# A change to a kernel

A Trainium2 kernel in Tile. Each change is traced through the code before it is run; then its result is given, and at the end why.

## The inputs

From the reference program:

~~~python
kernel_name = 'mk_conv_seq_d2_conv_nchw128_360a70'
~~~

The reference program's inputs, by name, type and shape:

~~~text
x: float32 [32, 128, 56, 56]
L0_conv_dw_kernel: float32 [128, 1, 7, 7]
L0_conv_dw_bias: float32 [128]
L0_conv_ln_gamma: float32 [128]
L0_conv_ln_beta: float32 [128]
L0_conv_Wg: float32 [128, 8]
L0_conv_bg: float32 [8]
L0_conv_W1: float32 [8, 128, 512]
L0_conv_b1: float32 [8, 512]
L0_conv_W2: float32 [8, 512, 128]
L0_conv_b2: float32 [8, 128]
L0_conv_layer_scale: float32 [128, 1, 1]
L1_conv_conv_w: float32 [64, 128, 3, 3]
L1_conv_bn1_g: float32 [64]
L1_conv_bn1_b: float32 [64]
L1_conv_bn1_m: float32 [64]
L1_conv_bn1_v: float32 [64]
L1_conv_cg1_w: float32 [4, 64, 1, 1]
L1_conv_cg1_b: float32 [4]
L1_conv_cgbn_g: float32 [4]
L1_conv_cgbn_b: float32 [4]
L1_conv_cgbn_m: float32 [4]
L1_conv_cgbn_v: float32 [4]
L1_conv_cg2_w: float32 [64, 4, 1, 1]
L1_conv_cg2_b: float32 [64]
L1_conv_tau: float32 [8, 1, 1]
~~~

## The kernel

This version passes the check below. Parts that the changes do not touch are left out, as marked.

~~~python
from contextlib import ExitStack
import concourse.bass as bass
import concourse.tile as tile
from concourse import mybir
from concourse._compat import with_exitstack
F32 = mybir.dt.float32
I32 = mybir.dt.int32
AF = mybir.ActivationFunctionType
ALU = mybir.AluOpType
AX = mybir.AxisListType
PSUM = bass.MemoryType.PSUM
DRAM = bass.MemoryType.DRAM
C = 128
H = W = 56
RP = 59
XL = 62 * RP + 6
NQ = H * RP
INT0 = 3 * RP + 3
NT = H // 2
E = 8
FF = 512
DD = 64
KF = 29
NPIX = H * W
P8 = 8
NB = H // P8
NP = NB * NB
NCB = NB + 1
PK = P8 * (P8 + 6)
CB = 8
PITCH = 144
BIG = 1.0e30
def interior(ap, h0, nh):
    at = INT0 + h0 * RP
    return ap[:, at : at + nh * RP].rearrange("p (h w) -> p h w", w=RP)[:, :, 0:W]
# ... lines 36 to 38 left out
def conv_seq_kernel(ctx: ExitStack, tc: tile.TileContext, t: dict, out: bass.AP, dbg: dict):
    nc = tc.nc
    NI = t["xp"].shape[0]
    HI = NI // 2
    J = HI * NP
    cap = int(1.25 * (NI * NPIX) / E)
    NSLOT = E * cap
    assert NI % 4 == 0 and cap % 4 == 0
    const = ctx.enter_context(tc.tile_pool(name="const", bufs=1))
    route = ctx.enter_context(tc.tile_pool(name="route", bufs=1))
    route2 = ctx.enter_context(tc.tile_pool(name="route2", bufs=1))
    dram = ctx.enter_context(tc.tile_pool(name="dram", bufs=1, space=DRAM))
    banks = tc.tile_pool(name="psum", bufs=8, space=PSUM)
    psum = banks.__enter__()
    def bank(name):
        return psum.tile([128, 512], F32, tag="bank", name=name)
    def load(pool, name, shape, src, eng=None):
        s = pool.tile(shape, F32, name=name, tag=name)
        (eng or nc.sync).dma_start(out=s, in_=src)
        return s
    ident = load(const, "ident", [128, 128], t["ident"])
    ones = const.tile([128, 128], F32, name="ones")
    nc.vector.memset(ones, 1.0)
    eps6 = const.tile([128, 1], F32, name="eps6")
    nc.vector.memset(eps6, 1.0e-6)
    xf = dram.tile([J * 128, PITCH], F32, name="xf")
    yf = dram.tile([NSLOT + 1, C], F32, name="yf")
    xfv = xf.rearrange("(j p) c -> p j c", p=128)
# ... lines 67 to 71 left out
    with tc.tile_pool(name="a1", bufs=1) as a1, tc.tile_pool(name="a2", bufs=2) as a2, tc.tile_pool(
        name="a3", bufs=3
    ) as a3, tc.tile_pool(name="a4", bufs=4) as a4:
# ... lines 75 to 105 left out
        def block(g, y, lg, t0, n):
# ... lines 107 to 109 left out
            made = {}
# ... lines 111 to 139 left out
            def across():
                made["yT"] = []
                for i0 in range(0, n, 4):
                    ni = min(4, n - i0)
                    pt = bank("pyt")
                    for i in range(ni):
                        nc.tensor.transpose(pt[:, i * 128 : (i + 1) * 128], y[:, t0 + i0 + i, :], ident)
                    yT = a4.tile([C, 512], F32, name="yT")
                    nc.scalar.copy(yT[:, : ni * 128], pt[:, : ni * 128])
                    made["yT"].append(yT)
            if n == 16:
                def logits():
                    pq = bank("plq")
                    for k in range(4):
                        nc.tensor.matmul(
                            pq[32 * k : 32 * (k + 1), :],
                            lhsT=wg,
                            rhs=made["yT"][k],
                            start=True,
                            stop=True,
                            tile_position=(0, 32 * k),
                        )
                    lq = made["lq"] = a2.tile([128, 512], F32, name="lq")
                    nc.scalar.copy(lq, pq)
                def back():
                    pl = bank("pl")
                    for i in range(4):
                        nc.tensor.transpose(
                            pl[:, i * 128 : (i + 1) * 128], made["lq"][:, i * 128 : (i + 1) * 128], ident
                        )
                    nc.vector.tensor_tensor(
                        out=lg[:, t0 : t0 + n, :].rearrange("p (k i) e -> p i k e", i=4),
                        in0=pl.rearrange("p (i k e) -> p i k e", i=4, k=4)[:, :, :, :E],
                        in1=bgB.unsqueeze(1).unsqueeze(1).broadcast_to([128, 4, 4, E]),
                        op=ALU.add,
                    )
            else:
                def logits():
                    pl = made["pl"] = bank("pl")
                    for i in range(n):
                        nc.tensor.matmul(
                            pl[:, i * E : (i + 1) * E],
                            lhsT=made["yT"][i // 4][:, i % 4 * 128 : (i % 4 + 1) * 128],
# ... lines 183 to 186 left out
                def back():
                    nc.vector.tensor_tensor(
                        out=lg[:, t0 : t0 + n, :],
                        in0=made["pl"][:, : n * E].rearrange("p (t e) -> p t e", e=E),
                        in1=bgB.unsqueeze(1).broadcast_to([128, n, E]),
                        op=ALU.add,
                    )
            return [stats, norm, across, logits, back]
        def choose(g, lg):
            cut = slice(g * TG, (g + 1) * TG)
# ... lines 197 to 199 left out
            for r in range(2):
# ... lines 201 to 203 left out
                nc.vector.tensor_reduce(out=top, in_=lg, axis=AX.X, op=ALU.max)
# ... lines 205 to 207 left out
                nc.vector.tensor_tensor(
                    out=cand, in0=cand, in1=revi.unsqueeze(1).broadcast_to(bE), op=ALU.mult
                )
                nc.vector.tensor_reduce(out=first, in_=cand, axis=AX.X, op=ALU.max)
# ... lines 212 to 214 left out
                if r == 0:
                    nc.vector.scalar_tensor_tensor(
# ... lines 217 to 220 left out
                        op0=ALU.mult,
                        op1=ALU.add,
                    )
                tops.append(top)
                hots.append(hot)
# ... lines 226 to 230 left out
            nc.scalar.activation(e1, e1, AF.Exp)
            nc.vector.tensor_scalar(out=e1, in0=e1, scalar1=1.0, scalar2=None, op0=ALU.min)
            nc.vector.tensor_scalar(out=m1, in0=e1, scalar1=1.0, scalar2=None, op0=ALU.add)
            nc.vector.reciprocal(m1, m1)
            nc.vector.tensor_scalar(out=m1, in0=m1, scalar1=0.5, scalar2=1.0, op0=ALU.max, op1=ALU.min)
            nc.vector.tensor_copy(w1, m1)
            nc.vector.tensor_tensor(out=w2, in0=e1, in1=m1, op=ALU.mult)
            nc.vector.tensor_copy(meta[:, :, 2], firsts[0][:, cut])
            nc.scalar.dma_start(out=xfv[:, cut, C:], in_=meta)
            hot = hots[0]
            nc.vector.tensor_tensor(out=hot, in0=hot, in1=hots[1], op=ALU.add)
            nc.vector.tensor_tensor(
# ... lines 243 to 245 left out
                op=ALU.mult,
# ... lines 247 to 249 left out
        def plan(g, y):
            lg = a2.tile([128, TG, E], F32, name="lg")
            at = {}
            t0 = 0
            for b, n in enumerate(sizes):
                for i, phase in enumerate(block(g, y, lg, t0, n)):
                    at.setdefault(b * 3 // 2 + i, []).append(phase)
                t0 += n
            last = max(at)
            at[last + 1] = [lambda: choose(g, lg)]
            return at
        behind = {}
        for g in range(HI // 2):
            y = a2.tile([128, TG, C], F32, name="y")
            for k in range(NS):
                conv(g, k * CB, y)
                for phase in behind.pop(k, []):
                    phase()
            for k in sorted(behind):
                for phase in behind[k]:
                    phase()
            behind = plan(g, y)
        for k in sorted(behind):
            for phase in behind[k]:
                phase()
    banks.__exit__(None, None, None)
    psum_c = tc.tile_pool(name="psum_c", bufs=6, space=PSUM)
    psum = psum_c.__enter__()
    psum_r = tc.tile_pool(name="psum_r", bufs=2, space=PSUM)
# ... lines 279 to 281 left out
    slot1 = route2.tile([128, J], I32, name="slot1")
    slot2 = route2.tile([128, J], I32, name="slot2")
# ... lines 284 to 287 left out
    with tc.tile_pool(name="b1", bufs=1) as b1, tc.tile_pool(name="b2", bufs=2) as b2, tc.tile_pool(
        name="c1", bufs=1
    ) as c1, tc.tile_pool(name="c2", bufs=2) as c2, tc.tile_pool(name="c4", bufs=4) as c4:
        below = load(b1, "below", [128, 128], t["below"])
        order = load(b1, "order", [128, 5, 128], t["order"])
        m_row, m_col, m_below, m_block, m_half = [order[:, i, :] for i in range(5)]
        reset = load(b1, "reset", [128, J], rowbc(t["reset"], 128))
        lane = load(b1, "lane", [128, 1], t["lane"])
        iota = load(b1, "iota", [128, WV], rowbc(t["iota"], 128))
        W1 = load(c1, "W1", [C, E, FF], t["W1"].rearrange("e c f -> c e f"))
# ... lines 298 to 300 left out
        b1t = load(c1, "b1t", [C, E, FF // C], t["b1"].rearrange("(e k) p -> p e k", e=E))
        b2t = load(c1, "b2t", [128, E * C], rowbc(t["b2"].rearrange("e c -> (e c)"), 128))
        lsB = load(c1, "lsB", [C, C], rowbc(t["layer_scale"], C))
        nc.vector.tensor_tensor(
# ... lines 305 to 307 left out
            op=ALU.mult,
        )
        b2v = b2t.rearrange("p (e c) -> p e c", e=E)
        nc.vector.tensor_tensor(out=b2v, in0=b2v, in1=lsB.unsqueeze(1).broadcast_to([128, E, C]), op=ALU.mult)
        zrow = c1.tile([1, C], F32, name="zrow")
        nc.vector.memset(zrow, 0.0)
        nc.sync.dma_start(out=yf[NSLOT : NSLOT + 1, :], in_=zrow)
        blocks = b1.tile([128, U, NC], F32, name="blocks")
        for u in range(U):
            nc.vector.tensor_scalar(
                out=blocks[:, u, :], in0=iota[:, :NC], scalar1=float(-u), scalar2=None, op0=ALU.add
            )
        token = b1.tile([128, WV], F32, name="token")
        nc.vector.tensor_scalar(
            out=token, in0=iota, scalar1=-128.0, scalar2=128.0, op0=ALU.add, op1=ALU.mult
        )
        nc.vector.tensor_scalar(out=token, in0=token, scalar1=lane, scalar2=None, op0=ALU.add)
        def count(op, thr, cnt, name):
            part = b2.tile([128, E], F32, name="part", tag="part")
            for e in range(E):
                junk = b2.tile([128, J], F32, name="junk", tag="junk")
                nc.vector.tensor_scalar(
# ... lines 330 to 335 left out
                    accum_out=part[:, e : e + 1],
# ... lines 337 to 342 left out
        for k in range(1, 25):
            step = 2.0 ** -k
            trial = b2.tile([128, E], F32, name="trial")
            cnt = b2.tile([128, E], F32, name="cnt")
            nc.vector.tensor_scalar(out=trial, in0=thr, scalar1=step, scalar2=None, op0=ALU.add)
            count(ALU.is_ge, trial, cnt, "pcnt")
            nc.vector.tensor_scalar(
                out=cnt, in0=cnt, scalar1=float(cap), scalar2=step, op0=ALU.is_ge, op1=ALU.mult
# ... lines 351 to 353 left out
        count(ALU.is_gt, thr, room, "pgt")
        nc.vector.tensor_scalar(out=room, in0=room, scalar1=-1.0, scalar2=float(cap), op0=ALU.mult, op1=ALU.add)
        HJ = J // 2
        NQB = J // NB
# ... lines 358 to 361 left out
        nc.vector.memset(s1f, float(NSLOT))
        nc.vector.memset(s2f, float(NSLOT))
        def listing(e, ids):
# ... lines 365 to 368 left out
            rows = b2.tile([128, NQB], F32, name="rows")
            base = b2.tile([128, NQB], F32, name="base")
            total = b2.tile([128, 1], F32, name="total")
            bank_ = {}
            steps = []
# ... lines 374 to 380 left out
            steps.append(masks)
            def along(h):
                cut = slice(h * HJ, (h + 1) * HJ)
                bank_["t"], bank_["u"] = rbank("prt"), rbank("pru")
                nc.tensor.matmul(bank_["t"][:, :HJ], lhsT=m_row, rhs=tie[:, cut], start=True, stop=True)
                nc.tensor.matmul(bank_["u"][:, :HJ], lhsT=m_col, rhs=tie[:, cut], start=True, stop=True)
            def along2(h):
                cut = slice(h * HJ, (h + 1) * HJ)
                nc.vector.tensor_tensor_scan(
# ... lines 390 to 393 left out
                    op0=ALU.mult,
# ... lines 395 to 399 left out
            for h in range(2):
                steps.append(lambda h=h: along(h))
                steps.append(lambda h=h: along2(h))
            def sums():
                nc.vector.tensor_copy(rows, incl.rearrange("p (q c) -> p q c", c=NB)[:, :, NB - 1])
                nc.vector.tensor_reduce(out=total, in_=rows, axis=AX.X, op=ALU.add)
            def rowsums():
                pb = bank_["b"] = rbank("prb")
                nc.tensor.matmul(pb[:, :NQB], lhsT=m_block, rhs=rows, start=True, stop=True)
                nc.tensor.matmul(pb[:, 128 : 128 + NQB], lhsT=m_below, rhs=rows, start=True, stop=True)
                nc.tensor.matmul(pb[:, 256:257], lhsT=m_half, rhs=total, start=True, stop=True)
            def ranks():
                pb = bank_["b"]
                nc.vector.tensor_copy(total, pb[:, 256:257])
                nc.vector.tensor_tensor_scan(
                    out=base, data0=onesj[:, :NQB], data1=pb[:, :NQB], initial=total, op0=ALU.mult, op1=ALU.add
                )
                nc.vector.tensor_tensor(out=base, in0=pb[:, 128 : 128 + NQB], in1=base, op=ALU.add)
                rv = rank.rearrange("p (q c) -> p q c", c=NB)
                nc.vector.tensor_tensor(
                    out=rv, in0=rv, in1=base.unsqueeze(2).broadcast_to([128, NQB, NB]), op=ALU.add
                )
            def kept():
                nc.vector.scalar_tensor_tensor(
                    out=tie, in0=rank, scalar=room[:, e : e + 1], in1=tie, op0=ALU.is_lt, op1=ALU.mult
                )
                nc.vector.tensor_tensor(out=keep, in0=keep, in1=tie, op=ALU.add)
            def before():
                nc.vector.tensor_tensor_scan(
                    out=incl, data0=onesj, data1=keep, initial=0.0, op0=ALU.mult, op1=ALU.add
# ... lines 430 to 435 left out
            def starts2():
                pb = bank_["s"]
                nc.vector.tensor_scalar(
                    out=start[:, 0:1], in0=pb[:, :1], scalar1=float(e * cap - NSLOT), scalar2=None, op0=ALU.add
# ... lines 440 to 443 left out
                nc.vector.tensor_scalar(
                    out=start[:, 2:3], in0=start[:, 1:2], scalar1=-1.0, scalar2=128.0, op0=ALU.mult, op1=ALU.add
                )
                nc.vector.tensor_tensor(out=start[:, 3:4], in0=pb[:, :1], in1=start[:, 1:2], op=ALU.subtract)
                nc.vector.tensor_scalar(
                    out=start[:, 3:4], in0=start[:, 3:4], scalar1=1.0 / 128, scalar2=None, op0=ALU.mult
# ... lines 450 to 453 left out
            def shifts():
# ... lines 455 to 457 left out
                nc.vector.scalar_tensor_tensor(
                    out=v[0][:, 128:], in0=rank, scalar=start[:, 2:3], in1=keep, op0=ALU.add, op1=ALU.mult
                )
            steps += [sums, rowsums, ranks, kept, before, starts, starts2, shifts]
            def move(k):
# ... lines 463 to 466 left out
                nc.vector.tensor_tensor(out=mv, in0=a, in1=bit, op=ALU.mult)
# ... lines 468 to 472 left out
            for k in range(nbit):
                steps.append(lambda k=k: move(k))
            val = b2.tile([128, U * 128], F32, name="val")
            hot = b2.tile([128, U, NC], F32, name="hot")
            def values():
                a = v[nbit % 2]
                vl = val[:, :WV]
                nc.vector.scalar_tensor_tensor(
                    out=vl, in0=a, scalar=128.0, in1=token, op0=ALU.mult, op1=ALU.add
                )
                nc.vector.scalar_tensor_tensor(out=vl, in0=a, scalar=0.0, in1=vl, op0=ALU.is_gt, op1=ALU.mult)
# ... lines 484 to 500 left out
            steps += [values, collect, done]
            def slots(r, s):
                if r == 0:
                    nc.vector.scalar_tensor_tensor(
                        out=incl, in0=incl, scalar=start[:, 0:1], in1=keep, op0=ALU.add, op1=ALU.mult
                    )
                nc.vector.scalar_tensor_tensor(
                    out=tie, in0=firsts[r], scalar=float(E - e), in1=incl, op0=ALU.is_equal, op1=ALU.mult
# ... lines 509 to 511 left out
            return steps, late
        def fetch(e, ids, c0):
# ... lines 514 to 517 left out
            pt = bank("pxt")
            for q in range(-(-ns // 128)):
                n = min(128, ns - q * 128)
                nc.gpsimd.indirect_dma_start(
                    out=xg[:n, q, :],
                    out_offset=None,
                    in_=xf,
                    in_offset=bass.IndirectOffsetOnAxis(ap=ids[:n, c0 + q : c0 + q + 1], axis=0),
                )
                nc.tensor.transpose(pt[:, q * 128 : q * 128 + n], xg[:n, q, :C], ident[:n, :n])
            gate = c4.tile([128, 4], F32, name="gate")
            gat2 = c4.tile([128, 4], F32, name="gat2")
            for n, q in spans(ns):
                for to, i, op in ((gate, 0, ALU.is_equal), (gat2, 1, ALU.not_equal)):
                    nc.vector.scalar_tensor_tensor(
                        out=to[:n, q],
                        in0=xg[:n, q, C + 2],
                        scalar=float(E - e),
                        in1=xg[:n, q, C + i],
                        op0=op,
                        op1=ALU.mult,
                    )
                nc.vector.tensor_tensor(out=gate[:n, q], in0=gate[:n, q], in1=gat2[:n, q], op=ALU.add)
            nc.vector.tensor_copy(xT[:, :ns], pt[:, :ns])
            return ns, xT, gate
        def spans(ns):
            full = ns // 128
            return ([(128, slice(0, full))] if full else []) + (
                [(ns % 128, slice(full, full + 1))] if ns % 128 else []
            )
        def expert(e, c0, ns, xT, gate):
            hT = c2.tile([C, FF // C, 512], F32, name="hT")
            for f in range(FF // C):
                ph = bank("ph")
# ... lines 552 to 554 left out
                nc.scalar.activation(hT[:, f, :ns], ph[:, :ns], AF.Gelu, bias=b1t[:, e, f : f + 1])
            py = bank("py")
# ... lines 557 to 568 left out
            for n, q in spans(ns):
# ... lines 570 to 573 left out
                    in1=b2v[:n, e : e + 1, :].broadcast_to([n, nq, C]),
                    op=ALU.add,
                )
                nc.vector.tensor_tensor(
                    out=yo[:n, q],
                    in0=yo[:n, q],
                    in1=gate[:n, q].unsqueeze(2).broadcast_to([n, nq, C]),
                    op=ALU.mult,
                )
                at = row0 + q.start * 128
                nc.sync.dma_start(
                    out=yf[at : at + nq * n, :].rearrange("(q p) c -> p q c", p=n), in_=yo[:n, q]
                )
        def idtile():
            return b2.tile([128, NC], I32, name="ids")
        ids = idtile()
        steps, late = listing(0, ids)
        for s in steps:
            s()
        chunks = list(range(0, NC, 4))
        now = fetch(0, ids, 0)
        for e in range(E):
            todo = late
            if e + 1 < E:
                ids2 = idtile()
                steps, late = listing(e + 1, ids2)
                todo = todo + steps
            per = -(-len(todo) // (len(chunks) - 1))
            for i, c0 in enumerate(chunks):
                if i + 1 < len(chunks):
                    then = fetch(e, ids, chunks[i + 1])
                elif e + 1 < E:
                    then = fetch(e + 1, ids2, 0)
                expert(e, c0, *now)
                now = then
                for s in todo[:per]:
                    s()
                todo = todo[per:]
            if e + 1 < E:
                ids = ids2
        nc.vector.tensor_copy(slot1, s1f)
        nc.vector.tensor_copy(slot2, s2f)
    psum_r.__exit__(None, None, None)
    psum_c.__exit__(None, None, None)
# ... lines 618 to 633 stand in the diff
        nc.vector.tensor_tensor(out=shift, in0=shift, in1=scale, op=ALU.mult)
# ... lines 635 to 645 stand in the diff
    rw = load(d1, "rw", [2 * W, 4 * KF], t["rw"])
# ... lines 647 to 795 stand in the diff
            ftf = feat[:, 8 * g * W : 8 * (g + 1) * W]
            nc.tensor.matmul(pre[:, : 8 * W], lhsT=attn, rhs=ftf, start=True, stop=True)
            nc.tensor.matmul(pim[:, : 8 * W], lhsT=meanw, rhs=ftf, start=True, stop=True)
            sr = d2.tile([128, 8 * W], F32, name="sr")
# ... lines 800 to 884 stand in the diff
    ang = 2 * np.pi * (np.outer(np.arange(H), k) % H) / H
    cos, sin = np.cos(ang), np.sin(ang)
    sin[:, 0] = 0
    sin[:, KF - 1] = 0
    R = np.concatenate([cos, sin], 1)
    alpha = np.tile(np.where((k == 0) | (k == KF - 1), 1.0, 2.0), 2)
    inv = (R * alpha / H).T
    eye = np.eye(2)
    rw = np.kron(eye, R)
    rh = np.einsum("hl,ab->habl", R, eye)
    ih = np.kron(eye, inv)
    iw = np.einsum("kw,ab->kabw", inv / 2, eye)
    blk = np.kron(np.eye(16), np.ones((8, 8)))
    p = np.arange(128)
    ph, pr, ps = p // 64, p // P8 % P8, p % P8
    half, row = ph[:, None] == ph[None, :], pr[:, None] == pr[None, :]
    one = half & (ps[:, None] == 0)
    m_row = (half & row).astype(f)
    m_block = one.astype(f)
    order = np.stack(
        [
            m_row,
            (half & row & (ps[:, None] < ps[None, :])).astype(f) - m_row,
            (one & (pr[:, None] < pr[None, :])).astype(f) - m_block,
            m_block,
            ((ph[:, None] < ph[None, :]) & (ps[:, None] == 0)).astype(f),
        ],
        1,
    )
    return {
        "ident": np.eye(128, dtype=f),
        "below": (p[:, None] < p[None, :]).astype(f),
        "order": order,
        "lane": p.astype(f)[:, None],
        "revi": (E - np.arange(E)).astype(f),
        "neg": ((blk - 1) * BIG).astype(f),
        "meanw": (blk / 8).astype(f),
        "eye2": np.tile(np.eye(DD), (2, 1)).astype(f),
        "rw": rw.astype(f),
        "rh": rh.reshape(2 * H, 4 * KF).astype(f),
        "ih": ih.astype(f),
        "iw": iw.reshape(4 * KF, 2 * W).astype(f),
    }
def layouts(np, v):
    f = np.float32
    x = np.asarray(v["x"])
    L0 = {k[8:]: np.asarray(a) for k, a in v.items() if k.startswith("L0_conv_")}
    L1 = {k[8:]: np.asarray(a) for k, a in v.items() if k.startswith("L1_conv_")}
    n = x.shape[0]
    xp = np.zeros((n, C, XL), f)
    xp[:, :, : 62 * RP].reshape(n, C, 62, RP)[:, :, 3 : 3 + H, 3 : 3 + W] = x
    big = np.zeros((n, C, NCB * P8, 3 + W + 3), f)
    big[:, :, 3 : 3 + H, 3 : 3 + W] = x
    x8 = np.zeros((n // 4, C // CB, P8, P8 + 6, CB, 2, 2, NCB, NB), f)
    for w in range(P8 + 6):
        cols = big[:, :, :, w : w + W : P8].reshape(2, n // 4, 2, C // CB, CB, NCB, P8, NB)
        x8[:, :, :, w] = cols.transpose(1, 3, 6, 4, 0, 2, 5, 7)
    taps = L0["dw_kernel"].reshape(C // CB, CB, 7, 7)
    wt = np.zeros((C // CB, P8, P8 + 6, CB, 2, P8, P8), f)
    for b in range(2):
        for r in range(P8):
            for ro in range(P8):
                dy = P8 * b + r - ro
                if 0 <= dy < 7:
# ... lines 949 to 962 stand in the diff
        "wt": wt.reshape(C // CB, PK, CB, 2, P8 * P8),
        "iota": np.arange(128 + n // 2 * NP, dtype=f),
        "reset": np.tile((np.arange(NB) > 0).astype(f), n // 2 * NB),
        "dw_bias": L0["dw_bias"],
        "ln_gamma": L0["ln_gamma"],
        "ln_beta": L0["ln_beta"],
        "Wg": np.concatenate([L0["Wg"], np.zeros((C, 32 - E), f)], 1),
        "bg": L0["bg"],
        "W1": L0["W1"],
        "b1": L0["b1"].reshape(E * FF // C, C),
        "W2": L0["W2"],
        "b2": L0["b2"],
# ... lines 975 to 982 stand in the diff
    }
def kernel(**inputs):
    import numpy as _np
    import concourse.bacc as _bacc
    import concourse.tile as _tile
    from concourse import mybir as _mybir
    from concourse.bass_utils import run_bass_kernel_spmd as _run
    nc = _bacc.Bacc("TRN2", target_bir_lowering=False, num_devices=1)
    arrays, t = {}, {}
    for name, a in {**layouts(_np, inputs), **constants(_np)}.items():
        a = _np.ascontiguousarray(a)
        arrays[f"in_{name}_dram"] = a
        t[name] = nc.dram_tensor(
            f"in_{name}_dram", a.shape, _mybir.dt.from_np(a.dtype), kind="ExternalInput"
        ).ap()
    shape = tuple(_np.asarray(inputs["x"]).shape)
    out = nc.dram_tensor("out_0_dram", shape, F32, kind="ExternalOutput").ap()
    with _tile.TileContext(nc) as tc:
        conv_seq_kernel(tc, t, out, {})
    r = _run(nc, [arrays], core_ids=[0])
    return r.results[0]["out_0_dram"]
~~~

## The check

Each version is built for the chip and then run in the instruction-level simulator with its race detector on. The run must end, and the outputs must be finite and agree with the reference within bounds. A version can fail by a data race, a semaphore race, a deadlock, NaN or inf, wrong values, a read of memory that it has not written, or a refusal by the build. The simulator fills memory that was never written with NaN and refuses most reads of bytes that still belong to an earlier tile. Tile gives a tile its slot at its first write; tiles of one tag take their slots in the order in which the code first writes them, while other ready work may be reordered; a deadlock over slots is found when the kernel is built. The race detector takes semaphore waits and drains, with what follows from them, as order. Queue order serves between TensorE's matmuls and transposes, except in the row-tile case below; on another engine it does not order a compute instruction's write after an earlier compute instruction's read, whatever the distance. It also counts as data races, when nothing orders them, two engines on one PSUM bank and 32-partition quadrant, reads included; two matmuls from different row tiles of one tiling mode into one bank and quadrant; and two Pool instructions in which different Q7 cores both read or both write the same 16 partitions, the cores being counted from each operand's start partition. A wait on an engine's compute instruction covers its earlier compute instructions. Most reads of SBUF or PSUM bytes last written under another tensor's name are refused, padding included.

## Change 1, to the kernel above

~~~diff
--- before.py
+++ after.py
@@ -618,16 +618,19 @@
     rkey.__exit__(None, None, None)
     d1 = ctx.enter_context(tc.tile_pool(name="d1", bufs=1))
     d2 = ctx.enter_context(tc.tile_pool(name="d2", bufs=2))
+    d3 = ctx.enter_context(tc.tile_pool(name="d3", bufs=3))
     d4 = ctx.enter_context(tc.tile_pool(name="d4", bufs=4))
-    psum = ctx.enter_context(tc.tile_pool(name="psum_d", bufs=7, space=PSUM))
+    ring = ctx.enter_context(tc.tile_pool(name="ring", bufs=5))
+    psum = ctx.enter_context(tc.tile_pool(name="psum_d", bufs=5, space=PSUM))
+    psumf = ctx.enter_context(tc.tile_pool(name="psum_f", bufs=2, space=PSUM))
     psum1 = ctx.enter_context(tc.tile_pool(name="psum_g", bufs=1, space=PSUM))
     eps5 = d1.tile([128, 1], F32, name="eps5")
     nc.vector.memset(eps5, 1.0e-5)
-    def batchnorm(name, n):
-        p = load(d1, name, [n, 5], t[name])
-        scale = d1.tile([n, 1], F32, name=name + "_scale")
-        shift = d1.tile([n, 1], F32, name=name + "_shift")
-        nc.scalar.activation(scale, p[:, 0:1], AF.Sqrt, bias=eps5[:n])
+    def batchnorm(name):
+        p = load(d1, name, [128, 5], t[name])
+        scale = d1.tile([128, 1], F32, name=name + "_scale")
+        shift = d1.tile([128, 1], F32, name=name + "_shift")
+        nc.scalar.activation(scale, p[:, 0:1], AF.Sqrt, bias=eps5)
         nc.vector.reciprocal(scale, scale)
         nc.vector.tensor_tensor(out=scale, in0=scale, in1=p[:, 1:2], op=ALU.mult)
         nc.vector.tensor_tensor(out=shift, in0=p[:, 4:5], in1=p[:, 3:4], op=ALU.subtract)
@@ -635,11 +638,11 @@
         nc.vector.tensor_tensor(out=shift, in0=shift, in1=p[:, 2:3], op=ALU.add)
         return scale, shift
     cw = load(d1, "cw", [C, 9, DD], t["conv_w"])
-    bsc, bsh = batchnorm("bn1", 128)
-    g1 = load(d1, "g1", [128, 8], t["cg1"])
-    g2 = load(d1, "g2", [8, 128], t["cg2"])
+    bsc, bsh = batchnorm("bn1")
+    g1 = load(d1, "g1", [128, 32], t["cg1"])
+    g2 = load(d1, "g2", [128, 128], t["cg2"])
     g2b = load(d1, "g2b", [128, 1], t["cg2_b"])
-    gsc, gbi = batchnorm("cgbn", 8)
+    gsc, gbi = batchnorm("cgbn")
     tau = load(d1, "tau", [128, 1], t["tau"])
     neg = load(d1, "neg", [128, 128], t["neg"])
     meanw = load(d1, "meanw", [128, 128], t["meanw"])
@@ -647,149 +650,164 @@
     rh = load(d1, "rh", [2 * H, 4 * KF], t["rh"])
     ih = load(d1, "ih", [4 * KF, 2 * H], t["ih"])
     iw = load(d1, "iw", [4 * KF, 2 * W], t["iw"])
-    def layer1_input(pr):
-        xps = []
+    NRB = NI // 2 * NB
+    rows = {}
+    def gather(r):
+        if r >= NRB:
+            return
+        xs = d3.tile([128, NB, C], F32, name="xs")
+        nc.sync.dma_start(out=xs, in_=xfv[:, r * NB : (r + 1) * NB, :C])
+        ys = []
+        for s in (slot1, slot2):
+            y = d4.tile([128, NB, C], F32, name="y")
+            for m in range(NB):
+                nc.gpsimd.indirect_dma_start(
+                    out=y[:, m, :],
+                    out_offset=None,
+                    in_=yf,
+                    in_offset=bass.IndirectOffsetOnAxis(ap=s[:, r * NB + m : r * NB + m + 1], axis=0),
+                )
+            ys.append(y)
+        rows[r] = xs, ys
+    def total(r):
+        if r >= NRB:
+            return
+        xs, ys = rows[r]
+        for y in ys:
+            nc.vector.tensor_tensor(out=xs, in0=xs, in1=y, op=ALU.add)
+    def place(r, xps):
+        xs, rb = rows.pop(r)[0], r % NB
+        for m0 in range(0, NB, 4):
+            nm = min(4, NB - m0)
+            pt = bank("pxs")
+            for m in range(nm):
+                nc.tensor.transpose(pt[:, m * 128 : (m + 1) * 128], xs[:, m0 + m, :], ident)
+            pv = pt[:, : nm * 128].rearrange("p (m i r s) -> p i r m s", m=nm, i=2, r=P8)
+            for i in range(2):
+                px = interior(xps[i], rb * P8, P8)[:, :, m0 * P8 : (m0 + nm) * P8]
+                px = px.rearrange("p r (m s) -> p r m s", m=nm)
+                nc.vector.tensor_tensor(out=px, in0=px, in1=pv[:, i], op=ALU.add)
+    def front(pr, xps, feat):
         for i in range(2):
-            xp = d4.tile([C, XL], F32, name="xp")
-            nc.sync.dma_start(out=xp, in_=t["xp"][pr + i * HI])
-            xps.append(xp)
-        def step(rb):
-            j0 = pr * NP + rb * NB
-            xs = d2.tile([128, NB, C], F32, name="xs")
-            nc.sync.dma_start(out=xs, in_=xfv[:, j0 : j0 + NB, :C])
-            for s in (slot1, slot2):
-                y = d4.tile([128, NB, C], F32, name="y")
-                for m in range(NB):
-                    nc.gpsimd.indirect_dma_start(
-                        out=y[:, m, :],
-                        out_offset=None,
-                        in_=yf,
-                        in_offset=bass.IndirectOffsetOnAxis(ap=s[:, j0 + m : j0 + m + 1], axis=0),
+            nc.sync.dma_start(out=xps[i], in_=t["xp"][pr + i * HI])
+        def feed(rb):
+            r = pr * NB + rb
+            place(r, xps)
+            total(r + 1)
+            gather(r + 3)
+        def taps(pf, g, k0):
+            for k in range(k0, k0 + 3):
+                o = ((k // 3) * 3 + 8 * g) * RP + (k % 3) * 3
+                for i in range(2):
+                    nc.tensor.matmul(
+                        pf[i * DD : (i + 1) * DD, : 8 * W],
+                        lhsT=cw[:, k, :],
+                        rhs=xps[i][:, o : o + 8 * RP].rearrange("p (h w) -> p h w", w=RP)[:, :, :W],
+                        start=(k == 0),
+                        stop=(k == 8),
                     )
-                nc.vector.tensor_tensor(out=xs, in0=xs, in1=y, op=ALU.add)
-            for m0 in range(0, NB, 4):
-                nm = min(4, NB - m0)
-                pt = bank("pxs")
-                for m in range(nm):
-                    nc.tensor.transpose(pt[:, m * 128 : (m + 1) * 128], xs[:, m0 + m, :], ident)
-                pv = pt[:, : nm * 128].rearrange("p (m i r s) -> p i r m s", m=nm, i=2, r=P8)
-                for i in range(2):
-                    px = interior(xps[i], rb * P8, P8)[:, :, m0 * P8 : (m0 + nm) * P8]
-                    px = px.rearrange("p r (m s) -> p r m s", m=nm)
-                    nc.vector.tensor_tensor(out=px, in0=px, in1=pv[:, i], op=ALU.add)
-        return xps, [lambda rb=rb: step(rb) for rb in range(NB)]
-    following = layer1_input(0)
-    def ahead():
-        if following[1]:
-            following[1].pop(0)()
-    while following[1]:
-        ahead()
-    def across(src, n, to, copy):
-        for i0 in range(0, n, 4):
+            if k0 == 6:
+                nc.scalar.activation(
+                    feat[:, 8 * g * W : 8 * (g + 1) * W], pf[:, : 8 * W], AF.Gelu, scale=bsc, bias=bsh
+                )
+        feed(0)
+        yield NB * 64
+        for g in range(NB):
+            if g + 1 < NB:
+                feed(g + 1)
+                yield NB * 64
+            pf = psumf.tile([128, 512], F32, name="pf")
+            for k0 in (0, 3, 6):
+                taps(pf, g, k0)
+                yield 3 * 8 * W
+    dve, act = nc.vector.tensor_copy, nc.scalar.copy
+    K2 = 2 * KF
+    def transform(src, n, m, by, to, copy, more=None):
+        M = by.shape[1]
+        def turn(i0):
             ni = min(4, n - i0)
             pt = bank("pt")
             for i in range(ni):
-                s = src(i0 + i)
-                m = to.shape[0]
-                nc.tensor.transpose(pt[:m, i * 128 : (i + 1) * 128], s, ident)
-            copy(
-                to[:, i0 : i0 + ni, :].rearrange("p i c -> p (i c)"),
-                pt[: to.shape[0], : ni * 128],
-            )
-            yield i0
-    def along(frm, i0, n, by, to, copy):
-        ni = min(4, n - i0)
-        M = by.shape[1]
-        pm = bank("pm")
-        for i in range(ni):
-            nc.tensor.matmul(
-                pm[:, i * M : (i + 1) * M], lhsT=frm[:, i0 + i, :], rhs=by, start=True, stop=True
-            )
-        copy(to(i0, ni), pm[:, : ni * M])
-    def transform(src, n, mid, by, to, copy1, copy2):
+                nc.tensor.transpose(pt[:m, i * 128 : (i + 1) * 128], src(i0 + i), ident)
+            mid = ring.tile([128, 4, 128], F32, name="mid")
+            dve(mid[:m, :ni, :].rearrange("p i c -> p (i c)"), pt[:m, : ni * 128])
+            return i0, ni, mid
+        def product(i0, ni, mid):
+            pm = bank("pm")
+            for i in range(ni):
+                nc.tensor.matmul(
+                    pm[:, i * M : (i + 1) * M], lhsT=mid[:m, i, :], rhs=by, start=True, stop=True
+                )
+            copy(to(i0, ni), pm[:, : ni * M])
+            if more:
+                more(i0, ni, mid)
         last = None
-        for i0 in across(src, n, mid, copy1):
-            if last is not None:
-                along(mid, last, n, by, to, copy2)
-            last = i0
-        along(mid, last, n, by, to, copy2)
-    dve, act = nc.vector.tensor_copy, nc.scalar.copy
-    K2 = 2 * KF
-    for pr in range(NI // 2):
-        xps = following[0]
-        following = layer1_input(pr + 1) if pr + 1 < NI // 2 else ([], [])
-        feat = d1.tile([128, NPIX], F32, name="feat")
-        F0 = d2.tile([2 * W, NT, 128], F32, name="F0", tag="mid")
+        for i0 in range(0, n, 4):
+            this = turn(i0)
+            yield this[1] * 64
+            if last:
+                product(*last)
+                yield last[1] * M
+            last = this
+        product(*last)
+        yield last[1] * M
+    def back(pr, xps, feat):
         T1 = d1.tile([128, H * K2], F32, name="T1", tag="chan")
         pg = psum1.tile([128, 128], F32, name="pg")
-        rows = across(lambda j: feat[:, j * 2 * W : (j + 1) * 2 * W], NT, F0, dve)
-        def behind(j0):
-            along(F0, j0, NT, rw, lambda j, n: T1[:, 2 * j * K2 : 2 * (j + n) * K2], act)
-            for j in range(j0, j0 + 4):
+        def gram(j0, nj, F0):
+            for j in range(nj):
                 nc.tensor.matmul(
-                    pg, lhsT=F0[:, j, :], rhs=F0[:, j, :], start=(j == 0), stop=(j == NT - 1)
-                )
-        for g in range(NT // 4 + 2):
-            if g < NT // 4:
-                h0 = 8 * g
-                pf = bank("pf")
-                for k in range(9):
-                    o = ((k // 3) * 3 + h0) * RP + (k % 3) * 3
-                    for i in range(2):
-                        nc.tensor.matmul(
-                            pf[i * DD : (i + 1) * DD, : 8 * W],
-                            lhsT=cw[:, k, :],
-                            rhs=xps[i][:, o : o + 8 * RP].rearrange("p (h w) -> p h w", w=RP)[:, :, :W],
-                            start=(k == 0),
-                            stop=(k == 8),
-                        )
-                nc.scalar.activation(
-                    feat[:, h0 * W : (h0 + 8) * W], pf[:, : 8 * W], AF.Gelu, scale=bsc, bias=bsh
-                )
-            if 0 < g <= NT // 4:
-                next(rows)
-            if g > 1:
-                behind(4 * (g - 2))
-            if g in (3, 6):
-                ahead()
-        T2 = d2.tile([2 * H, KF, 128], F32, name="T2", tag="mid")
+                    pg, lhsT=F0[: 2 * W, j, :], rhs=F0[: 2 * W, j, :],
+                    start=(j0 + j == 0), stop=(j0 + j == NT - 1),
+                )
+        yield from transform(
+            lambda j: feat[:, j * 2 * W : (j + 1) * 2 * W], NT, 2 * W, rw,
+            lambda j, n: T1[:, 2 * j * K2 : 2 * (j + n) * K2], act, gram,
+        )
+        yield -1
+        nrm = d2.tile([128, 1], F32, name="nrm")
+        gb = d2.tile([128, 128], F32, name="gb")
+        at_ = d2.tile([128, 128], F32, name="at_")
+        attn = d2.tile([128, 128], F32, name="attn")
+        mx = d2.tile([128, 1], F32, name="mx")
+        zs = d2.tile([128, 1], F32, name="zs")
+        def weights1():
+            nc.vector.scalar_tensor_tensor(
+                out=gb, in0=pg, scalar=1.0, in1=ident, op0=ALU.mult, op1=ALU.mult, accum_out=nrm
+            )
+            nc.scalar.activation(nrm, nrm, AF.Sqrt, scale=float(NPIX), bias=eps6)
+            nc.vector.reciprocal(nrm, nrm)
+            nc.vector.tensor_scalar(
+                out=gb, in0=pg, scalar1=nrm, scalar2=float(NPIX), op0=ALU.mult, op1=ALU.mult
+            )
+        def weights2():
+            pgt = bank("pgt")
+            nc.tensor.transpose(pgt[:, :128], gb, ident)
+            nc.vector.tensor_scalar(
+                out=at_, in0=pgt[:, :128], scalar1=nrm, scalar2=tau, op0=ALU.mult, op1=ALU.mult
+            )
+            nc.vector.tensor_tensor(out=at_, in0=at_, in1=neg, op=ALU.add)
+            nc.vector.tensor_reduce(out=mx, in_=at_, axis=AX.X, op=ALU.max, negate=True)
+            nc.scalar.activation(at_, at_, AF.Exp, bias=mx, accum_out=zs)
+            nc.vector.reciprocal(zs, zs)
+            nc.vector.tensor_scalar(out=at_, in0=at_, scalar1=zs, scalar2=None, op0=ALU.mult)
+        def weights3():
+            pat = bank("pat")
+            nc.tensor.transpose(pat[:, :128], at_, ident)
+            nc.vector.tensor_copy(attn, pat[:, :128])
         Q = d1.tile([128, K2, K2], F32, name="Q")
         Qv = Q.rearrange("p (a k) l -> p k a l", a=2)
-        transform(
-            lambda k: T1[:, bass.DynSlice(k, 2 * H, step=KF)],
-            KF,
-            T2,
-            rh,
-            lambda k, n: Qv[:, k : k + n],
-            dve,
-            lambda o, i: act(o, i.rearrange("p (k a l) -> p k a l", a=2, l=K2)),
-        )
-        ahead()
-        nrm = d2.tile([128, 1], F32, name="nrm")
-        gb = d2.tile([128, 128], F32, name="gb")
-        nc.vector.scalar_tensor_tensor(
-            out=gb, in0=pg, scalar=1.0, in1=ident, op0=ALU.mult, op1=ALU.mult, accum_out=nrm
-        )
-        nc.scalar.activation(nrm, nrm, AF.Sqrt, scale=float(NPIX), bias=eps6)
-        nc.vector.reciprocal(nrm, nrm)
-        nc.vector.tensor_scalar(
-            out=gb, in0=pg, scalar1=nrm, scalar2=float(NPIX), op0=ALU.mult, op1=ALU.mult
-        )
-        pgt = bank("pgt")
-        nc.tensor.transpose(pgt[:, :128], gb, ident)
-        at_ = d2.tile([128, 128], F32, name="at_")
-        nc.vector.tensor_scalar(out=at_, in0=pgt[:, :128], scalar1=nrm, scalar2=tau, op0=ALU.mult, op1=ALU.mult)
-        nc.vector.tensor_tensor(out=at_, in0=at_, in1=neg, op=ALU.add)
-        mx = d2.tile([128, 1], F32, name="mx")
-        nc.vector.tensor_reduce(out=mx, in_=at_, axis=AX.X, op=ALU.max, negate=True)
-        zs = d2.tile([128, 1], F32, name="zs")
-        nc.scalar.activation(at_, at_, AF.Exp, bias=mx, accum_out=zs)
-        nc.vector.reciprocal(zs, zs)
-        nc.vector.tensor_scalar(out=at_, in0=at_, scalar1=zs, scalar2=None, op0=ALU.mult)
-        pat = bank("pat")
-        nc.tensor.transpose(pat[:, :128], at_, ident)
-        attn = d2.tile([128, 128], F32, name="attn")
-        nc.vector.tensor_copy(attn, pat[:, :128])
+        parts = {1: weights1, 7: weights2, 13: weights3}
+        for i, w in enumerate(
+            transform(
+                lambda k: T1[:, bass.DynSlice(k, 2 * H, step=KF)], KF, 2 * H, rh,
+                lambda k, n: Qv[:, k : k + n],
+                lambda o, p: act(o, p.rearrange("p (k a l) -> p k a l", a=2, l=K2)),
+            )
+        ):
+            if i in parts:
+                parts[i]()
+            yield w
         def attend(g):
             pre = bank("pre")
             pim = bank("pim")
@@ -800,85 +818,125 @@
             si = d2.tile([128, 8 * W], F32, name="si")
             nc.scalar.activation(sr, pre[:, : 8 * W], AF.Square)
             nc.scalar.activation(si, pim[:, : 8 * W], AF.Square)
-            nc.vector.tensor_tensor(out=sr, in0=sr, in1=si, op=ALU.add)
+            nc.vector.tensor_tensor(out=ftf, in0=sr, in1=si, op=ALU.add)
+            return 2 * 8 * W
+        def attended(g):
             for i in range(2):
-                oa = d2.tile([DD, 8, W], F32, name="oa")
+                oa = ring.tile([128, 8 * W], F32, name="oa", tag="o")
+                ov = oa[:DD].rearrange("p (h w) -> p h w", w=W)
                 nc.scalar.activation(
-                    oa.rearrange("p h w -> p (h w)"), sr[i * DD : (i + 1) * DD, :], AF.Sqrt
-                )
-                nc.vector.tensor_tensor(out=oa, in0=oa, in1=interior(xps[i], 8 * g, 8)[:DD], op=ALU.add)
-                nc.sync.dma_start(out=out[pr + i * HI, :DD, 8 * g : 8 * g + 8, :], in_=oa)
+                    oa[:DD], feat[i * DD : (i + 1) * DD, 8 * g * W : 8 * (g + 1) * W], AF.Sqrt
+                )
+                nc.vector.tensor_tensor(out=ov, in0=ov, in1=interior(xps[i], 8 * g, 8)[:DD], op=ALU.add)
+                nc.sync.dma_start(out=out[pr + i * HI, :DD, 8 * g : 8 * g + 8, :], in_=ov)
         cc, cs = Q[:, :KF, :KF], Q[:, :KF, KF:]
         scq, ssq = Q[:, KF:, :KF], Q[:, KF:, KF:]
         X = d1.tile([128, 2, KF, KF], F32, name="X")
         Y = d1.tile([128, 2, KF, KF], F32, name="Y")
         nc.vector.tensor_tensor(out=X[:, 0], in0=cc, in1=ssq, op=ALU.subtract)
         nc.vector.tensor_tensor(out=X[:, 1], in0=cc, in1=ssq, op=ALU.add)
+        yield attend(0)
         nc.vector.tensor_tensor(out=Y[:, 0], in0=scq, in1=cs, op=ALU.add)
         nc.vector.tensor_tensor(out=Y[:, 1], in0=scq, in1=cs, op=ALU.subtract)
+        yield attend(1)
+        yield attend(2)
         Xf = X.rearrange("p s k l -> p (s k l)")
         Yf = Y.rearrange("p s k l -> p (s k l)")
         NF = 2 * KF * KF
-        rest = list(range(NT // 4))
-        for f0 in range(0, NF, 421):
-            f1 = min(NF, f0 + 421)
-            attend(rest.pop(0))
-            pq = bank("pq")
-            nc.tensor.matmul(pq[:8, : f1 - f0], lhsT=g1, rhs=Xf[:, f0:f1], start=True, stop=True)
-            c1_ = d2.tile([8, 421], F32, name="c1_")
-            nc.scalar.activation(c1_[:, : f1 - f0], pq[:8, : f1 - f0], AF.Gelu, scale=gsc, bias=gbi)
-            pq2 = bank("pq2")
-            nc.tensor.matmul(pq2[:, : f1 - f0], lhsT=g2, rhs=c1_[:, : f1 - f0], start=True, stop=True)
-            gt = d2.tile([128, 421], F32, name="gt")
-            nc.scalar.activation(gt[:, : f1 - f0], pq2[:, : f1 - f0], AF.Sigmoid, bias=g2b)
-            nc.vector.tensor_tensor(out=Xf[:, f0:f1], in0=Xf[:, f0:f1], in1=gt[:, : f1 - f0], op=ALU.mult)
-            nc.vector.tensor_tensor(out=Yf[:, f0:f1], in0=Yf[:, f0:f1], in1=gt[:, : f1 - f0], op=ALU.mult)
-            if len(rest) == 5:
-                ahead()
+        NQ4 = -(-NF // 4)
+        starts = [min(k * NQ4, NF - NQ4) for k in range(4)]
+        pq = bank("pq")
+        for k, f0 in enumerate(starts):
+            nc.tensor.matmul(
+                pq[32 * k : 32 * (k + 1), :NQ4], lhsT=g1, rhs=Xf[:, f0 : f0 + NQ4], start=True, stop=True,
+                tile_position=(0, 32 * k),
+            )
+        c1_ = d1.tile([128, NQ4], F32, name="c1_")
+        nc.scalar.activation(c1_, pq[:, :NQ4], AF.Gelu, scale=gsc, bias=gbi)
+        yield NQ4
+        yield attend(3)
+        pq2 = [bank("pq2") for f0 in starts]
+        for k in range(4):
+            q = slice(32 * k, 32 * (k + 1))
+            nc.tensor.matmul(
+                pq2[k][:, :NQ4], lhsT=g2[q, :], rhs=c1_[q, :], start=True, stop=True,
+                tile_position=(32 * k, 0),
+            )
+        for k, f0 in enumerate(starts):
+            gt = d2.tile([128, NQ4], F32, name="gt")
+            nc.scalar.activation(gt, pq2[k][:, :NQ4], AF.Sigmoid, bias=g2b)
+            f = slice(k * NQ4, f0 + NQ4)
+            new = slice(f.start - f0, NQ4)
+            nc.vector.tensor_tensor(out=Xf[:, f], in0=Xf[:, f], in1=gt[:, new], op=ALU.mult)
+            nc.vector.tensor_tensor(out=Yf[:, f], in0=Yf[:, f], in1=gt[:, new], op=ALU.mult)
+        yield NQ4
         nc.vector.tensor_tensor(out=cc, in0=X[:, 1], in1=X[:, 0], op=ALU.add)
         nc.vector.tensor_tensor(out=ssq, in0=X[:, 1], in1=X[:, 0], op=ALU.subtract)
         nc.vector.tensor_tensor(out=scq, in0=Y[:, 0], in1=Y[:, 1], op=ALU.add)
         nc.vector.tensor_tensor(out=cs, in0=Y[:, 0], in1=Y[:, 1], op=ALU.subtract)
-        while rest:
-            attend(rest.pop(0))
-        ahead()
-        T3 = d2.tile([4 * KF, KF, 128], F32, name="T3", tag="mid")
+        for g in range(4, NB):
+            yield attend(g)
+        yield -2
         T4 = d1.tile([128, K2 * H], F32, name="T4", tag="chan")
-        transform(
-            lambda k: Q[:, 2 * k : 2 * k + 2, :].rearrange("p a l -> p (a l)"), KF, T3, ih,
-            lambda k, n: T4[:, 2 * k * H : 2 * (k + n) * H], dve, act,
+        for i, w in enumerate(
+            transform(
+                lambda k: Q[:, 2 * k : 2 * k + 2, :].rearrange("p a l -> p (a l)"), KF, 4 * KF, ih,
+                lambda k, n: T4[:, 2 * k * H : 2 * (k + n) * H], act,
+            )
+        ):
+            if i % 2 and i // 2 < NB:
+                attended(i // 2)
+            yield w
+        yield -1
+        def absolute(at, pm):
+            j0, nj = at
+            for i in range(2):
+                ob = ring.tile([128, 8 * W], F32, name="ob", tag="o")
+                ov = ob[DD:].rearrange("p (b j w) -> p b j w", b=2, w=W)
+                nc.scalar.activation(
+                    ov, pm[i * DD : (i + 1) * DD].rearrange("p (j b w) -> p b j w", b=2, w=W), AF.Abs
+                )
+                px = xps[i][DD:, INT0 : INT0 + H * RP].rearrange("p (b j w) -> p b j w", b=2, w=RP)
+                nc.vector.tensor_tensor(out=ov, in0=ov, in1=px[:, :, j0 : j0 + nj, :W], op=ALU.add)
+                po = out[pr + i * HI, DD:].rearrange("c (b j) w -> c b j w", b=2)
+                nc.sync.dma_start(out=po[:, :, j0 : j0 + nj, :], in_=ov)
+        yield from transform(
+            lambda j: T4[:, bass.DynSlice(j, 4 * KF, step=NT)], NT, 4 * KF, iw,
+            lambda j, n: (j, n), absolute,
         )
-        ahead()
-        T5 = d2.tile([4 * KF, NT, 128], F32, name="T5", tag="mid")
-        def absolute(j0, pm):
-            for i in range(2):
-                ob = d2.tile([128, 2, 4, W], F32, name="ob")
-                nc.scalar.activation(
-                    ob[DD:],
-                    pm[i * DD : (i + 1) * DD].rearrange("p (j b w) -> p b j w", b=2, w=W),
-                    AF.Abs,
-                )
-                px = xps[i][DD:, INT0 : INT0 + H * RP].rearrange("p (b j w) -> p b j w", b=2, w=RP)
-                nc.vector.tensor_tensor(out=ob[DD:], in0=ob[DD:], in1=px[:, :, j0 : j0 + 4, :W], op=ALU.add)
-                po = out[pr + i * HI, DD:].rearrange("c (b j) w -> c b j w", b=2)
-                nc.sync.dma_start(out=po[:, :, j0 : j0 + 4, :], in_=ob[DD:])
-        def finish(j0):
-            pm = bank("pm")
-            for j in range(4):
-                nc.tensor.matmul(
-                    pm[:, j * 2 * W : (j + 1) * 2 * W], lhsT=T5[:, j0 + j, :], rhs=iw, start=True, stop=True
-                )
-            absolute(j0, pm[:, : 8 * W])
-        last = None
-        for j0 in across(lambda j: T4[:, bass.DynSlice(j, 4 * KF, step=NT)], NT, T5, dve):
-            if last is not None:
-                finish(last)
-                if j0 == 16:
-                    ahead()
-            last = j0
-        finish(last)
-        while following[1]:
-            ahead()
+    MAIN = 2 * (NT * (64 + 4 * KF) + KF * (64 + 4 * KF)) + NT * 128 + NB * 16 * W + KF * KF
+    FRONT = NB * (NB * 64 + 9 * 8 * W)
+    LEAD = MAIN // 6
+    for r in range(3):
+        gather(r)
+    total(0)
+    def pair():
+        return (
+            [d4.tile([C, XL], F32, name="xp") for i in range(2)],
+            d2.tile([128, NPIX], F32, name="feat"),
+        )
+    this = pair()
+    for w in front(0, *this):
+        pass
+    for pr in range(NI // 2):
+        then, steps = None, iter(())
+        if pr + 1 < NI // 2:
+            then = pair()
+            steps = front(pr + 1, *then)
+        made = fed = 0
+        for w in back(pr, *this):
+            made += max(w, 0)
+            goal = max(0, made - LEAD) * FRONT // (MAIN - LEAD)
+            if w < 0:
+                goal = max(goal, fed - w * 3 * 8 * W)
+            while fed < goal:
+                f = next(steps, None)
+                if f is None:
+                    break
+                fed += f
+        for w in steps:
+            pass
+        this = then
 def constants(np):
     f = np.float32
     k = np.arange(KF)
@@ -949,14 +1007,14 @@
                     for so in range(P8):
                         for dx in range(7):
                             wt[:, r, so + dx, :, b, ro, so] = taps[:, :, dy, dx]
-    cg1 = np.zeros((2, DD, 2, 4), f)
-    cg2 = np.zeros((2, 4, 2, DD), f)
+    cg1 = np.zeros((2, DD, 32), f)
+    cg2 = np.zeros((4, 32, 2, DD), f)
     for i in range(2):
-        cg1[i, :, i, :] = L1["cg1_w"].reshape(4, DD).T
-        cg2[i, :, i, :] = L1["cg2_w"].reshape(DD, 4).T
+        cg1[i, :, 4 * i : 4 * i + 4] = L1["cg1_w"].reshape(4, DD).T
+        cg2[:, 4 * i : 4 * i + 4, i, :] = L1["cg2_w"].reshape(DD, 4).T
     zero = np.zeros(DD, f)
     def bn(v, g, b, m, bias):
-        return np.tile(np.stack([v, g, b, m, bias], 1), (2, 1))
+        return np.tile(np.stack([v, g, b, m, bias], 1), (128 // len(v), 1))
     return {
         "xp": xp,
         "x8": x8.reshape(n // 4, C // CB, PK, CB, 4 * NCB * NB),
@@ -975,8 +1033,8 @@
         "layer_scale": L0["layer_scale"].reshape(C),
         "conv_w": L1["conv_w"].transpose(1, 2, 3, 0).reshape(C, 9, DD),
         "bn1": bn(L1["bn1_v"], L1["bn1_g"], L1["bn1_b"], L1["bn1_m"], zero),
-        "cg1": cg1.reshape(128, 8),
-        "cg2": cg2.reshape(8, 128),
+        "cg1": cg1.reshape(128, 32),
+        "cg2": cg2.reshape(128, 128),
         "cgbn": bn(L1["cgbn_v"], L1["cgbn_g"], L1["cgbn_b"], L1["cgbn_m"], L1["cg1_b"]),
         "cg2_b": np.tile(L1["cg2_b"], 2)[:, None],
         "tau": np.tile(np.repeat(L1["tau"].reshape(8), 8), 2)[:, None],
~~~

### Trace

1. Hunks in order.
   - Pools: new `d3` (bufs 3), `ring` (bufs 5), `psum_d` 7→5, new `psum_f` 2, `psum_g` 1.
   - `batchnorm` is always 128 partitions; `g1` is [128,32], `g2` is [128,128].
   - `layer1_input` becomes `gather`/`total`/`place` plus the generator `front`.
   - `across`/`along` become one generator `transform` with ring tiles `mid`.
   - The pair loop becomes generator `back`; attention writes squares into `feat`; the gate conv is packed in four row/column tiles.
   - The driver interleaves `back(pr)` with `front(pr+1)`.
   - Host: `cg1`, `cg2` and `bn` are reshaped to match.

2. PSUM: 5+2+1 = 8 banks, and `psum_c` and `psum_r` are exited before. The largest holder on tag `bank` is `pq2 = [bank("pq2") for f0 in starts]`, four tiles written before their Sigmoids. `pq` is read by the Gelu before them, and `pre`/`pim` of `attend(3)` have readers already emitted. Four live out of five, with no `yield` between the four matmuls and their readers, so `place` cannot take a bank in between. `transform` yields only after `dve(mid...)` has read `pt`, or after `copy` has read `pm`.

3. Does the prologue exhaust `y`? `for r in range(3): gather(r)` asks for 6 `y` tiles from 4 slots, and `total(0)`, which frees two, comes later in the code. The first indirect DMA of `gather(2)` waits for a slot. `total(0)` needs only the `gather(0)` DMAs, earlier on the Pool queue, and `xs` 0, and takes no slot. As other ready work may be reordered, the Vector adds run, release `y` 0 and 1, and `gather(2)` proceeds. There is no cycle.

4. Steady state: in `feed` at r=0, `place(0)` frees `xs` 0, `total(1)` frees its two `y`, then `gather(3)` takes one `xs` and two `y`; row 2 holds the other two. At r=6, `total(7)` finds row 7, gathered at r=4. The next front starts with `place(7)`, already totalled. At r=NRB-1 both `total` and `gather` return. Each row is popped once, after its total.

5. Does the convolution read rows before their residual is added? `taps(pf, g, ...)` starts at padded row 8g and reads to 8g+13, hence interior rows up to 8g+10. `feed(g + 1)` was emitted before and fills rows up to 8g+15. For g=0, feeds 0 and 1 suffice; for g=3, feed 4; for g=6, the rest is bottom padding. Highest end: (6+48)*59+6+472 = 3664 = XL. Padding comes from the full `xp` DMA. Tile orders the partial overlaps.

6. Accumulation: `pf` stays open over yields, yet has its own bank in `psum_f`, and its two groups sit in different quadrants (0-63, 64-127). The Trainium skill's PSUM page makes the clear per bank × quadrant, so neither `start` clears the other. `pg` is alone in `psum_g`; `start=(j0 + j == 0)` is true once and `stop` at 27. `weights1` reads it only after the first transform has finished.

7. `transform` by hand, n=29: groups 0,4,...,28, the last with ni=1. Yields are 8 turns and 8 products, indices 0..15. Thus `parts` 1, 7 and 13 all fire, `attn` existing before `attend(0)`. In the T4 transform odd i from 1 to 13 gives `attended(0..6)`; all seven `attend` calls came before. Columns are 4*116=464 or 4*112=448, under 512. Only `mid[:m, :ni]` is written, and `mid[:m, i, :]` or `F0[: 2 * W, j, :]` with 2W=112=m is read.

8. `feat` in place: the first transform transposes all of it before any `attend` exists. In `attend`, `out=ftf` follows both matmuls reading `ftf`, through the Squares of their banks. `feat` has two slots: `front(pr+1)` writes the other one, and the third is first written after `back(pr)` has been fully emitted. `xp` needs 4 of 4 slots; the fifth likewise comes after `back(0)`. `T1` and `T4` share one `chan` slot: T1's last reads are in the second transform, before T4's first write.

9. Packed gate: NF=1682, NQ4=421, starts 0, 421, 842, 1261. The `pq` outputs are quadrants 32k of one bank from column tiles (0, 32k), full row height; different column tiles may share a bank. All four quadrants are written over 421 columns, so the Gelu reads nothing unwritten.
   For k=3, `f`=1263..1682 and `new`=2..421, both 419 long: elements 1261 and 1262 are scaled once only. All `pq` matmuls precede the scaling of Xf.

10. Row tiles: `pq2[k]` uses partitions 32k of `g2` and `c1_`, with `tile_position=(32 * k, 0)`. The Trainium skill's TensorE page asks the row position to equal the operands' start at 0/32/64/96, and it does. Queue order fails across row tiles of one tiling mode, and one bank and quadrant may not take two of them when nothing orders them. Each k has its own bank, and each bank changes owner only after an ACT or DVE reader that waited for the earlier write. The next `c1_` write waits for the matmuls that read it.

11. Host values: `cg1` puts image i in columns 4i..4i+3, the rest zero; each block of `cg2` repeats rows 4i..4i+3, the rest zero. `cgbn` tiled 32 times gives parameter p%4, matching both 4i+c and the 32k shift. Padding channels give Gelu(gbi), finite, times zero. `bn1` has length 64 and is tiled twice, as before. Each `load` shape equals its array's shape.

12. Output: `absolute` receives the tuple (j,n) from `to`; `ov` is (b j w) with 2·4·56=448. The Vector add has both SBUF inputs starting at partition 64; `attended` has both at 0, so no quadrant mismatch. All seven groups of NT=28 are full, and DMA views are equivalent to the earlier ones. Tag `o` has equal shapes for `oa` and `ob`.

13. SBUF: additions are xs 3584, mid 10240, o 8960, feat 12544 and g1 96, total 35424 bytes. Removals are the old `mid` 2*14848=29696, oa/ob 7168 and c1_ 1684, total 38548. The sum falls.

14. Driver: `front` and `back` yields affect pacing only. A negative w adds work and `next(steps, None)` ends cleanly; leftovers drain before `this = then`. The last pair has an empty iterator. Closures take `pr` as an argument, and `psum` in `bank` is the newly assigned pool.

15. Weighing: no fault was followed to its end. The riskiest new access is the row-tiled write group `pq2[k][:, :NQ4]`, closed by the list of four separate banks; next is the `y` oversubscription in the prologue, closed by `total(0)` needing only row 0 and no slot. The forecast is a pass, with residual doubt on the builder's handling of the new tile positions and slots.

Verdict before the run: it passes the check (chance of passing: 88 in 100).

### Result

The version passed the check. It also gave the right result on a Trainium2 chip.

## Why change 1 passed

A near version read memory that it had not written, or went out of bounds:

~~~text
RuntimeError: Attempt to read data for psum tensor pq_27541 (id: 2198) accessed memory that's potentially conflicting with
  - pim_27500 (line 54, id: 2193)
~~~

From that version to this one (the hunks that bear on the fault; one other is left out):

~~~diff
--- before.py
+++ after.py
@@ -844,31 +844,31 @@
         Yf = Y.rearrange("p s k l -> p (s k l)")
         NF = 2 * KF * KF
-        cuts = [slice(f0, min(NF, f0 + 421)) for f0 in range(0, NF, 421)]
+        NQ4 = -(-NF // 4)
+        starts = [min(k * NQ4, NF - NQ4) for k in range(4)]
         pq = bank("pq")
-        for k, f in enumerate(cuts):
-            nf = f.stop - f.start
+        for k, f0 in enumerate(starts):
             nc.tensor.matmul(
-                pq[32 * k : 32 * (k + 1), :nf], lhsT=g1, rhs=Xf[:, f], start=True, stop=True,
+                pq[32 * k : 32 * (k + 1), :NQ4], lhsT=g1, rhs=Xf[:, f0 : f0 + NQ4], start=True, stop=True,
                 tile_position=(0, 32 * k),
             )
-        c1_ = d1.tile([128, 421], F32, name="c1_")
-        nc.scalar.activation(c1_, pq[:, :421], AF.Gelu, scale=gsc, bias=gbi)
-        yield 421
+        c1_ = d1.tile([128, NQ4], F32, name="c1_")
+        nc.scalar.activation(c1_, pq[:, :NQ4], AF.Gelu, scale=gsc, bias=gbi)
+        yield NQ4
         yield attend(3)
-        pq2 = [bank("pq2") for f in cuts]
-        for k, f in enumerate(cuts):
-            nf = f.stop - f.start
+        pq2 = [bank("pq2") for f0 in starts]
+        for k in range(4):
             q = slice(32 * k, 32 * (k + 1))
             nc.tensor.matmul(
-                pq2[k][:, :nf], lhsT=g2[q, :], rhs=c1_[q, :nf], start=True, stop=True,
+                pq2[k][:, :NQ4], lhsT=g2[q, :], rhs=c1_[q, :], start=True, stop=True,
                 tile_position=(32 * k, 0),
             )
-        for k, f in enumerate(cuts):
-            nf = f.stop - f.start
-            gt = d2.tile([128, 421], F32, name="gt")
-            nc.scalar.activation(gt[:, :nf], pq2[k][:, :nf], AF.Sigmoid, bias=g2b)
-            nc.vector.tensor_tensor(out=Xf[:, f], in0=Xf[:, f], in1=gt[:, :nf], op=ALU.mult)
-            nc.vector.tensor_tensor(out=Yf[:, f], in0=Yf[:, f], in1=gt[:, :nf], op=ALU.mult)
-        yield 421
+        for k, f0 in enumerate(starts):
+            gt = d2.tile([128, NQ4], F32, name="gt")
+            nc.scalar.activation(gt, pq2[k][:, :NQ4], AF.Sigmoid, bias=g2b)
+            f = slice(k * NQ4, f0 + NQ4)
+            new = slice(f.start - f0, NQ4)
+            nc.vector.tensor_tensor(out=Xf[:, f], in0=Xf[:, f], in1=gt[:, new], op=ALU.mult)
+            nc.vector.tensor_tensor(out=Yf[:, f], in0=Yf[:, f], in1=gt[:, new], op=ALU.mult)
+        yield NQ4
         nc.vector.tensor_tensor(out=cc, in0=X[:, 1], in1=X[:, 0], op=ALU.add)
         nc.vector.tensor_tensor(out=ssq, in0=X[:, 1], in1=X[:, 0], op=ALU.subtract)
~~~

The easiest place to break is the last of the four packed gate pieces. `NF` is 1682 and `NQ4` is 421, so three full pieces leave only 419 columns.

The near version cut the last piece as 1263 to 1682. It wrote `pq[32 * k : 32 * (k + 1), :nf]` with `nf` = 419, then read `pq[:, :421]` on all 128 partitions. Columns 419 and 420 of partitions 96 to 127 were never written as `pq`. They still held `pim`, whose matmul fills `8 * W` = 448 columns of a bank. The message names `pq` and `pim` but no instruction; the Gelu activation is the only instruction in the code that reads `pq`.

This version uses `starts = [min(k * NQ4, NF - NQ4) for k in range(4)]`, giving 0, 421, 842 and 1261, and every matmul writes `:NQ4`. The overlap of 1261 and 1262 is harmless: all `pq` matmuls read `Xf` before any scaling, and `f = slice(k * NQ4, f0 + NQ4)` with `new` from 2 to 421 scales each element once. The deciding rule, that most reads of bytes last written under another tensor's name are refused, comes from the message and the stated check.

The trace in hindsight. Step 9 decided it: it computed the starts, saw 421 columns written in all four quadrants, and followed the two overlapping elements to a single scaling. Step 15 ranks `pq2` and the `y` slots as riskiest, while the near version broke at `pq`, which step 9 had already closed. The result settles the open doubts of step 15, the builder's handling of the tile positions and of six `y` tiles asked from four slots before `total(0)`. No second fault was named.

To carry over. When pieces of an uneven split are packed into partition groups of one PSUM bank and read by one full-width instruction, check that the shortest piece writes every column read. If an overlapping start makes it full, check that in-place updates touch each element once and follow all reads of the old values.
